# Moving the max-row and attention-sum DMAs from the SP queue to the ScalarE queue, with the SP order of reads changed to match

A Trainium2 kernel in raw Bass, reviewed for correctness before it was run.

## The reference

~~~python
import numpy as np
import jax
import jax.numpy as jnp
def _softmax(x, axis=-1):
    return jax.nn.softmax(x, axis=axis)
def _gelu(x):
    return jax.nn.gelu(x, approximate=True)
def _silu(x):
    return jax.nn.silu(x)
def _sigmoid(x):
    return jax.nn.sigmoid(x)
def _layernorm(x, axis=-1, eps=1e-05):
    m = jnp.mean(x, axis=axis, keepdims=True)
    v = jnp.var(x, axis=axis, keepdims=True)
    return (x - m) / jnp.sqrt(v + eps)
def _scatter_add(tgt, idx, src, axis=0):
    return tgt.at[idx].add(src)
def _segment_sum(src, seg, n):
    return jax.ops.segment_sum(src, seg, n)
kernel_name = 'mk_flamingo_gated_d1_seqx_r8_fb990f'
def setup_inputs(seed: int=0):
    np.random.seed(seed)
    _w = jnp.asarray
    def _rec_inputs():
        import jax
        import jax.numpy as jnp
        _rk = jax.random.key(seed)
        x = 7.22e-05 + 1 * jax.random.normal(jax.random.fold_in(_rk, 1), (32, 64, 256), jnp.float32)
        _lenS = 64 - jax.random.randint(jax.random.fold_in(_rk, 7), (32,), 0, max(1, 64 // 4) + 1, jnp.int32)
        _lenS2 = 64 - jax.random.randint(jax.random.fold_in(_rk, 8), (32,), 0, max(1, 64 // 4) + 1, jnp.int32)
        _ctx_2048P = jax.random.normal(jax.random.fold_in(_rk, 11), (32, 16, 256), jnp.float32)
        _ctx_2048c = jax.random.dirichlet(jax.random.fold_in(_rk, 511), 0.3 * jnp.ones((16,), jnp.float32), (32, 64))
        _ctx_2048t = jnp.einsum('bsk,bkd->bsd', _ctx_2048c, _ctx_2048P)
        _ctx_2048t = _ctx_2048t * jax.lax.rsqrt(jnp.mean(jnp.square(_ctx_2048t)) + 1e-12) * 0.953939
        ctx_2048 = 4.13588e-05 + 0.999923 * (_ctx_2048t + 0.3 * jax.random.normal(jax.random.fold_in(_rk, 611), (32, 64, 256), jnp.float32))
        _g = jax.random.normal(jax.random.fold_in(_rk, 9001), (2, 1), jnp.float32)
        _g = jnp.sign(_g) * jnp.maximum(jnp.abs(_g), 1.0) + (_g == 0) * 1.0
        g_xattn = _g[0]
        g_ffn = _g[1]
        return (x, ctx_2048, g_xattn, g_ffn)
    x, ctx_2048, g_xattn, g_ffn = _rec_inputs()
    def _L0_xattn_setup():
        import jax, jax.numpy as jnp
        import numpy as np
        N_HEAD = 8
        key = jax.random.key(seed)
        k1, k2, k3 = jax.random.split(key, 3)
        B, D, L = (4, 128, 256)
        q = jax.random.normal(k1, (B, D, L), dtype=jnp.float32)
        k = jax.random.normal(k2, (B, D, L), dtype=jnp.float32)
        v = jax.random.normal(k3, (B, D, L), dtype=jnp.float32)
        gamma = jnp.ones((), dtype=jnp.float32)
        return {'q': q, 'k': k, 'v': v, 'gamma': gamma}
    _L0_xattn_all = _L0_xattn_setup()
    _L0_xattn_in = {k: v for k, v in _L0_xattn_all.items() if k in ('gamma',)}
    del _L0_xattn_all
    def _L0_ffn_setup():
        import jax, jax.numpy as jnp
        import numpy as np
        ALPHA = 1.702
        LIMIT = 7.0
        TOP_K = 4
        B, S, H = (1, 128, 256)
        E, D = (16, 256)
        key = jax.random.key(seed)
        ks = jax.random.split(key, 7)
        s = 0.02
        return {'hidden_states': jax.random.normal(ks[0], (B, S, H), dtype=jnp.float32), 'router_weight': jax.random.normal(ks[1], (E, H), dtype=jnp.float32) * s, 'router_bias': jax.random.normal(ks[2], (E,), dtype=jnp.float32) * s, 'gate_up_proj': jax.random.normal(ks[3], (E, H, 2 * D), dtype=jnp.float32) * s, 'gate_up_proj_bias': jax.random.normal(ks[4], (E, 2 * D), dtype=jnp.float32) * s, 'down_proj': jax.random.normal(ks[5], (E, D, H), dtype=jnp.float32) * s, 'down_proj_bias': jax.random.normal(ks[6], (E, H), dtype=jnp.float32) * s}
    _L0_ffn_all = _L0_ffn_setup()
    _L0_ffn_in = {k: v for k, v in _L0_ffn_all.items() if k in ('router_weight', 'router_bias', 'gate_up_proj', 'gate_up_proj_bias', 'down_proj', 'down_proj_bias')}
    del _L0_ffn_all
    return {'x': x, 'ctx_2048': ctx_2048, 'g_xattn': g_xattn, 'g_ffn': g_ffn, 'L0_xattn_gamma': _L0_xattn_in['gamma'], 'L0_ffn_router_weight': _L0_ffn_in['router_weight'], 'L0_ffn_router_bias': _L0_ffn_in['router_bias'], 'L0_ffn_gate_up_proj': _L0_ffn_in['gate_up_proj'], 'L0_ffn_gate_up_proj_bias': _L0_ffn_in['gate_up_proj_bias'], 'L0_ffn_down_proj': _L0_ffn_in['down_proj'], 'L0_ffn_down_proj_bias': _L0_ffn_in['down_proj_bias']}
def reference(x, ctx_2048, g_xattn, g_ffn, L0_xattn_gamma, L0_ffn_router_weight, L0_ffn_router_bias, L0_ffn_gate_up_proj, L0_ffn_gate_up_proj_bias, L0_ffn_down_proj, L0_ffn_down_proj_bias):
    import jax
    import jax.numpy as jnp
    def _L0_xattn_ref(q, k, v, gamma):
        import jax, jax.numpy as jnp
        import numpy as np
        N_HEAD = 8
        B, Dq, Lq = q.shape
        Dv, Lk = (v.shape[-2], v.shape[-1])
        h = N_HEAD
        dq = Dq // h
        dv = Dv // h
        qh = q.reshape(B, h, dq, Lq)
        kh = k.reshape(B, h, dq, Lk)
        vh = v.reshape(B, h, dv, Lk)
        scale = 1.0 / jnp.sqrt(jnp.asarray(dq, dtype=q.dtype))
        qk = jnp.einsum('bhdq,bhdl->bhql', qh, kh) * scale
        sm = jax.nn.softmax(qk, axis=-1)
        ret = jnp.einsum('bhql,bhdl->bhdq', sm, vh)
        ret = ret.reshape(B, Dv, Lq)
        return gamma * ret
    def _L0_ffn_ref(hidden_states, router_weight, router_bias, gate_up_proj, gate_up_proj_bias, down_proj, down_proj_bias):
        import jax, jax.numpy as jnp
        import numpy as np
        ALPHA = 1.702
        LIMIT = 7.0
        TOP_K = 4
        B, S, H = (1, 128, 256)
        E, D = (16, 256)
        batch, seq, hdim = hidden_states.shape
        x = hidden_states.reshape(-1, hdim)
        T = x.shape[0]
        logits = x @ router_weight.T + router_bias
        top_val, top_idx = jax.lax.top_k(logits, TOP_K)
        top_val = jax.nn.softmax(top_val, axis=-1)
        router_scores = jnp.zeros_like(logits).at[jnp.arange(T)[:, None], top_idx].set(top_val)
        gate_up = jnp.einsum('th,ehd->etd', x, gate_up_proj) + gate_up_proj_bias[:, None, :]
        gate = gate_up[..., ::2]
        up = gate_up[..., 1::2]
        gate = jnp.minimum(gate, LIMIT)
        up = jnp.clip(up, -LIMIT, LIMIT)
        glu = gate * jax.nn.sigmoid(gate * ALPHA)
        out = jnp.einsum('etd,edh->eth', (up + 1.0) * glu, down_proj) + down_proj_bias[:, None, :]
        out = out * router_scores.T[:, :, None]
        out = out.sum(axis=0)
        return out.reshape(batch, seq, hdim)
    x = x + jnp.tanh(g_xattn[0]) * _L0_xattn_ref(_layernorm(x, axis=-1), ctx_2048, ctx_2048, L0_xattn_gamma)
    x = x + jnp.tanh(g_ffn[0]) * _L0_ffn_ref(_layernorm(x, axis=-1), L0_ffn_router_weight, L0_ffn_router_bias, L0_ffn_gate_up_proj, L0_ffn_gate_up_proj_bias, L0_ffn_down_proj, L0_ffn_down_proj_bias)
    return x
_drawn_inputs = setup_inputs
def setup_inputs(seed=0):
    import zlib
    import numpy as np
    out = dict(_drawn_inputs(seed))
    spreads = {}
    factors = {'L0_ffn_router_weight': 2.862,
     'L0_ffn_router_bias': 25.836,
     'L0_ffn_gate_up_proj_bias': 34.473,
     'L0_ffn_down_proj_bias': 7.615}
    for name, (base, spread) in spreads.items():
        noise = np.random.default_rng([zlib.crc32(name.encode()), seed]).standard_normal(out[name].shape)
        drawn = base * np.exp(spread * noise) if base else spread * noise
        out[name] = jnp.asarray(drawn.astype(out[name].dtype))
    for name, factor in factors.items():
        out[name] = (out[name] * factor).astype(out[name].dtype)
    return out
~~~

## The kernel before

This version passed the check below.

Parts that the change does not touch are left out, as marked.

~~~python
from contextlib import ExitStack
import concourse.bass as bass
from concourse import mybir
F32 = mybir.dt.float32
BF16 = mybir.dt.bfloat16
U32 = mybir.dt.uint32
I32 = mybir.dt.int32
ALU = mybir.AluOpType
ACT = mybir.ActivationFunctionType
AX = mybir.AxisListType
IndexOnAxis = bass.IndirectOffsetOnAxis
P = 128
EPS = 1e-5
ALPHA = 1.702
LIMIT = 7.0
HEADS = 8
TOPK = 4
MROW = 96
MB_PARTS = 3
def flamingo_gated_kernel(nc, x, ctx_in, g_xattn, g_ffn, gamma, router_w, router_b,
                          gate_up, gate_up_b, down, down_b, out):
    NB, CH, L = x.shape
    DH = CH // HEADS
    E, H, F2 = gate_up.shape
    D = F2 // 2
    TOK = NB * CH
    NT = TOK // P
    PAIRS = 2 * HEADS
    HC = H // P
    SCALE = float(DH) ** -0.5
    NPROD = 6
    STK = NPROD * DH
    REGION = P + TOK
    ROWS = E * REGION + P
    YSLOTS = 12
    PW = H + E
    MT = TOK * TOPK // P + E
    MWORDS = MT // 4 + 1
    SKIP = 2 * TOK * TOPK
# ... lines 40 to 43 left out
    stacks = nc.dram_tensor("stacks", [NT, 2 * NPROD, P, L], BF16, kind="Internal").ap()
    att_raw = nc.dram_tensor("att_raw", [NB * 2, P, L], F32, kind="Internal").ap()
    rden_dram = nc.dram_tensor("rden_dram", [NB * HEADS, L], F32, kind="Internal").ap()
    xd = nc.dram_tensor("xd", [ROWS, PW], F32, kind="Internal").ap()
    yd = nc.dram_tensor("yd", [TOPK * TOK, H], F32, kind="Internal").ap()
    with ExitStack() as stack:
        def sb(name, shape, dt):
            return stack.enter_context(nc.sbuf_tensor(name, shape, dt))
        def sem(name):
            return stack.enter_context(nc.semaphore(name))
        bank = [stack.enter_context(nc.psum_tensor(f"bank{i}", [P, 512], F32)) for i in range(8)]
        S1, ST = bank[0:2], bank[2:4]
        PV, MVB, HB, RB = bank[4:8]
        GU, XTB, ATB, YB = bank[0:2], bank[2], bank[3], bank[4:6]
# ... lines 58 to 62 left out
        cv = area[:, 512:1024].rearrange("p (s l) -> p s l", s=2)
        stk = area[:, 4096:12288].bitcast(BF16).rearrange("p (s two j l) -> p s two j l", s=4, two=2, j=HEADS)
        bias_dn = area[:, 0:E * H].rearrange("p (e f) -> p e f", e=E)
        bias_gu = area[:, E * H:E * H + E * F2].rearrange("p (e f) -> p e f", e=E)
        work = sb("work", [P, 7680], F32)
        prob = work[:, 0:4096].rearrange("p (s l) -> p s l", s=HEADS)
        vt = work[:, 4096:5120].rearrange("p (s c j v) -> p s c j v", s=2, c=2, j=PAIRS)
        osb = work[:, 5120:5632]
        qf = work[:, 5632:5888]
        kr = work[:, 5888:6144]
        parts = work[:, 6144:7680].bitcast(BF16).rearrange("p (s n l) -> p s n l", s=2, n=2 * MB_PARTS)
        Q3, Q2, Q1, K1, K2, K3 = range(6)
        xt = work[:, 0:4 * PW].rearrange("p (s f) -> p s f", s=4)
# ... lines 76 to 96 left out
        mrem = sb("mrem", [P, 2, PAIRS], F32)
        mpart = sb("mpart", [P, 2, MB_PARTS, PAIRS], BF16)
        mT = sb("mT", [MB_PARTS * PAIRS, 2, P], BF16)
        nat = sb("nat", [P, 2, L], F32)
        den = sb("den", [P, 2, 32], F32)
# ... lines 102 to 147 left out
        names = """passed x_in small_in w_in bias_in consts gates_ready wr_T wr_ready
            stats1 var1 var2 rstd1 q_ready k1_ready q1_ready kr_ready rem_ready k2_ready q2_ready split_ready stats1_link
            scores scores_T max_ready exp_ready pv_ready mpart_ready mpart_link m_T m_T_copied
            v_T v_T_copied o_copied rden_ready x1_ready x1_link stats2 stats2_link rstd2 h_ready h_T
            h_T_copied logits route_link route1 ranks route2 scattered counts table_link tile_rows_ready tile_rows_T table_ready stacks_set zpay_set late_link late_consts
            x_T x_T_copied gu_ready act_T act_T_copied y_ready y_copied biased gate_ready sig_ready act_link
            act_ready dest_ready wts_link wts_ready exp_w fin_ready rd_out zero_in x_in_late setup_link sum_link pow_link""".split()
        S = {n: sem(n) for n in names}
        parts_out = [sem(f"parts_out{i}") for i in range(2)]
        stk_in = [sem(f"stk_in{i}") for i in range(4)]
        mrow_in = [sem(f"mrow_in{i}") for i in range(4)]
        cs_in = [sem(f"cs_in{i}") for i in range(2)]
        cv_in = [sem(f"cv_in{i}") for i in range(2)]
        o_out = sem("o_out")
        nat_in = [sem(f"nat_in{i}") for i in range(2)]
        rdb_in = sem("rdb_in")
# ... lines 164 to 168 left out
        class Step:
            def __init__(self, half, odd):
                self.half, self.odd, self.loop = half, odd, not isinstance(half, int)
            def on(self, lag):
                return self.loop or 0 <= 2 * self.half + self.odd - lag < NT
            def tile(self, lag):
                a, odd = divmod(self.odd - lag, 2)
                return 2 * self.half + 2 * a + odd, self.half + a, odd
            def least(self, v, small):
                return self.loop or v >= small
        LAST = NT + 5
# ... lines 180 to 187 left out
        def wait(eng, step, s, v):
            if step.least(v, 1):
                eng.wait_ge(s, v)
        def settle(eng):
            eng.sem_inc(S["passed"], 1)
        def chain(eng, s, per, u):
            count = [0]
            def link(ins):
                count[0] += 1
                assert count[0] <= per
                ins.then_inc(s, 1)
                eng.wait_ge(s, u * per + count[0])
            return link
        def chunk_loop(eng, body):
            for i in range(-1, 4):
                body(i // 4, i % 4)
            with eng.Fori(1, MT // 4 - 1) as quarter:
                for r in range(4):
                    body(quarter, r)
            for i in range(MT - 4, MT + 2):
                body(i // 4, i % 4)
        def etile(quarter, r, lag):
            a, slot = divmod(r - lag, 4)
            i = 4 * quarter + 4 * a + slot
            return i, quarter + a, slot, (not isinstance(i, int)) or 0 <= i < MT
        def tile_rows(rows, u):
            return rows[bass.ds(P * u, P)].rearrange("(a d) l -> d a l", d=DH)
        def experts_of(eng, quarter):
            held_word = eng.value_load(tab_word[0:1, bass.ds(quarter, 1)], min_val=0, max_val=2 ** 24 - 1)
            return lambda k: (held_word >> (4 * (k + 2))) & (E - 1)
        block = stack.enter_context(nc.Block())
        @block.sync
        def _(sp):
            for t in range(2):
                sp.dma_start(xs[:, t], tile_rows(x_rows, t)).then_inc(S["x_in"], 16)
            sp.dma_start(cs[:, 0], tile_rows(ctx_rows, 0)).then_inc(cs_in[0], 16)
            sp.dma_start(gates[:, 0:1], g_xattn.rearrange("(a b) -> a b", a=1).to_broadcast([P, 1])).then_inc(S["small_in"], 16)
            sp.dma_start(gates[:, 1:2], g_ffn.rearrange("(a b) -> a b", a=1).to_broadcast([P, 1])).then_inc(S["small_in"], 16)
            sp.dma_start(gates[:, 2:3], gamma.to_broadcast([P, 1])).then_inc(S["small_in"], 16)
            sp.dma_start(br[:], router_b.rearrange("(a e) -> a e", a=1).to_broadcast([P, E])).then_inc(S["small_in"], 16)
            sp.dma_start(wr_nat[:], router_w).then_inc(S["small_in"], 16)
            def stack_read(s, u, uh, r, b):
                sp.wait_ge(parts_out[r], 48 * (uh + 1))
                settle(sp)
                wait(sp, s, S["scores_T"], PAIRS * (u - 2) + HEADS * (b + 1))
                settle(sp)
                src = stacks[bass.ds(u, 1)].rearrange("o (two i) (d a) l -> (o i d) two a l", two=2, a=PAIRS)
                slot = 2 * r + b
                sp.dma_start(stk[0:STK, slot], src[:, :, HEADS * b:HEADS * (b + 1)]).then_inc(stk_in[slot], 16)
            def bias_load(to, rows, four):
                some = slice(4 * four, 4 * four + 4)
                sp.dma_start(to[:, some], rows[some].unsqueeze(0).to_broadcast([P, 4, rows.shape[1]])).then_inc(S["bias_in"], 16)
            def slot_bias(slot):
                sp.wait_ge(S["scores_T"], HEADS * (2 * NT - 3 + slot))
                bias_load(bias_gu, gate_up_b, slot)
            def max_rows(s, b):
                n = 2 * s.tile(0)[0] + b - 1
                slot = (2 * s.odd + b - 1) % 4
                sp.wait_ge(S["m_T_copied"], n + 1)
                sp.dma_start(stk[MROW:MROW + MB_PARTS, slot, 0], mT[:, (b - 1) % 2]).then_inc(mrow_in[slot], 16)
            def sums_out(s, b):
                n = 2 * s.tile(0)[0] + b - 3
                sp.wait_ge(S["o_copied"], n + 1)
                settle(sp)
                sp.dma_start(att_raw[bass.ds(2 * n, 2)].rearrange("a p l -> p a l"),
                             osb[:].rearrange("p (a l) -> p a l", a=2)).then_inc(o_out, 16)
            def body(s):
                t = None if s.loop else 2 * s.half + s.odd
                if s.on(3):
                    u, uh, r = s.tile(3)
                    sp.wait_ge(S["rden_ready"], u + 1)
                    settle(sp)
                    to = rden_dram[bass.ds(16 * u, 16)].rearrange("a (s i) -> (a s) i", s=8)
                    sp.dma_start(to, rden[:, r]).then_inc(S["rd_out"], 16)
                if s.on(0):
                    stack_read(s, *s.tile(0), 1)
                if s.on(-2) and (s.loop or t > -2):
                    u, uh, r = s.tile(-2)
                    wait(sp, s, S["rem_ready"], u - 1)
                    settle(sp)
                    sp.dma_start(cs[:, r], tile_rows(ctx_rows, u)).then_inc(cs_in[r], 16)
                if s.on(1):
                    max_rows(s, 0)
                if t == NT:
                    slot_bias(1)
                if s.on(-1):
                    u, uh, r = s.tile(-1)
                    wait(sp, s, S["v_T"], u - 1)
                    settle(sp)
                    sp.dma_start(cv[:, r], ctx_rows[bass.ds(P * u, P)]).then_inc(cv_in[r], 16)
                    sp.wait_ge(S["split_ready"], u + 1)
                    settle(sp)
                    to = stacks[bass.ds(u, 1)].rearrange("o n p l -> p (o n) l")
                    for first, step, part, n in ((1, 2, Q3, 6), (2, 4, Q1, 3), (0, 4, Q2, 3)):
                        sp.dma_start(to[:, first:first + step * (n - 1) + 1:step],
                                     parts[:, r, part:part + n]).then_inc(parts_out[r], 16)
                if s.on(2):
                    sums_out(s, 0)
                if t == NT - 1:
                    bias_load(bias_dn, down_b, 2)
                if s.on(3):
                    u, uh, r = s.tile(3)
                    sp.wait_ge(S["rd_out"], 16 * (u + 1))
                    settle(sp)
                    wait(sp, s, S["x1_ready"], u)
                    settle(sp)
                    src = rden_dram[bass.ds(16 * u, 16)].unsqueeze(0).to_broadcast([DH, 16, L])
                    sp.dma_start(rdb[:], src).then_inc(rdb_in, 16)
                if s.on(-1):
                    if t == -1:
                        sp.wait_ge(S["stacks_set"], 2)
                    stack_read(s, *s.tile(-1), 0)
                if s.on(2):
                    u, uh, r = s.tile(2)
                    sp.wait_ge(o_out, 32 * (u + 1))
                    settle(sp)
                    src = att_raw[bass.ds(4 * u, 4)].rearrange("a (j r) l -> r (a j) l", r=32)
                    wait(sp, s, S["rden_ready"], u - 1)
                    settle(sp)
                    sp.dma_start(den[:, r], src[DH].rearrange("a (s i) -> a s i", s=8)).then_inc(nat_in[r], 16)
                    wait(sp, s, S["x1_ready"], u - 1)
                    settle(sp)
                    sp.dma_start(nat[:, r], src[0:DH]).then_inc(nat_in[r], 16)
                if t == NT:
                    bias_load(bias_dn, down_b, 0)
                if t == NT + 1:
                    slot_bias(3)
                if s.on(0):
                    max_rows(s, 1)
                    expert = s.tile(0)[0]
                    sp.dma_start(wgu[:, expert], gate_up[expert].rearrange("(c p) f -> p c f", p=P)).then_inc(S["w_in"], 16)
                if s.on(1):
                    sums_out(s, 1)
                if s.on(0):
                    sp.dma_start(wdn[:, expert], down[expert].rearrange("(c p) f -> p c f", p=P)).then_inc(S["w_in"], 16)
                if t in range(4):
                    sp.wait_ge(S["zpay_set"], 1)
                    to = xd[4 * t * REGION:4 * (t + 1) * REGION].rearrange("(e r) f -> r e f", e=4)
                    sp.dma_start(to[0:P], zpay[:].unsqueeze(1).to_broadcast([P, 4, PW])).then_inc(S["zero_in"], 16)
                if t == 4:
                    sp.dma_start(xd[E * REGION:ROWS], zpay[:]).then_inc(S["zero_in"], 16)
                if t == NT - 2:
                    bias_load(bias_dn, down_b, 1)
                if t == NT - 1:
                    bias_load(bias_dn, down_b, 3)
                    slot_bias(0)
                if t == NT:
                    slot_bias(2)
            for t in range(2, NT):
                sp.dma_start(xs[:, t], tile_rows(x_rows, t)).then_inc(S["x_in_late"], 16)
            steps(sp, body)
            sp.wait_ge(S["tile_rows_ready"], 1)
            sp.wait_ge(S["zero_in"], 16 * (E // 4 + 1))
            for r in range(2):
                sp.wait_ge(sc_out[r], 16 * TOPK * NT // 2)
            def expert_loads(quarter, r):
                i, iq, slot, on = etile(quarter, r, -1)
                if on:
                    if not isinstance(iq, int) or iq >= 1:
                        sp.wait_ge(S["x_T"], i - 3)
                        sp.wait_ge(S["dest_ready"], i - 3)
                    row = sp.value_load(tab_row[0:1, bass.ds(i, 1)], min_val=0, max_val=ROWS - P)
                    sp.dma_start(xt[:, slot], xd[bass.ds(row, P)]).then_inc(xt_in[slot], 16)
            chunk_loop(sp, expert_loads)
            for r in range(4):
                sp.wait_ge(y_out[r], 16 * (MT // 4))
            yv = yd.rearrange("(k t p) f -> t p k f", k=TOPK, p=P)
            for u in range(YSLOTS):
                sp.dma_start(yk[:, u], yv[u]).then_inc(yk_in[u], 16)
            for u in range(NT):
                sp.wait_ge(S["fin_ready"], u + 1)
                if u + YSLOTS < NT:
                    sp.dma_start(yk[:, u], yv[u + YSLOTS]).then_inc(yk_in[u], 16)
                sp.dma_start(tile_rows(out_rows, u), xs[:, u]).then_inc(fin_out, 16)
            sp.wait_ge(fin_out, 16 * NT)
        @block.gpsimd
        def _(pool):
            link = chain(pool, S["setup_link"], 12, 0)
            link(nc.gpsimd.memset(zpay[:, 0:H], 0.0))
            nc.gpsimd.memset(zpay[:, H:PW].bitcast(U32), SKIP).then_inc(S["zpay_set"], 1)
            link(nc.gpsimd.memset(ident[:], 0.0))
            link(nc.gpsimd.affine_select(out=ident[:], in_=ident[:], compare_op=ALU.not_equal, fill=1.0, base=0,
                                         pattern=[[-1, P]], channel_multiplier=1))
            link(nc.gpsimd.tensor_copy(identb[:], ident[:]))
            link(nc.gpsimd.memset(ones[:], 1.0))
# ... lines 373 to 384 left out
            def late_consts():
                nc.gpsimd.memset(stk[:, :, 0].bitcast(F32), 0.0).then_inc(S["stacks_set"], 1)
                nc.gpsimd.memset(etab[:], 0.0)
                nc.gpsimd.memset(upto[:], 1.0)
# ... lines 389 to 393 left out
            def rstd(rs, u, r, got, done):
                pool.wait_ge(got, u + 1)
                settle(pool)
                nc.gpsimd.tensor_tensor(rs[:, r, 1:2], rs[:, r, 0:1], minus_half[:], ALU.pow).then_inc(done, 1)
            def max_parts(s, b):
                n = 2 * s.tile(0)[0] + b
# ... lines 400 to 402 left out
                wait(pool, s, S["m_T"], n - 1)
                settle(pool)
                link(nc.gpsimd.tensor_copy(mpart[:, b, 0], mx[:, b]))
                link(nc.gpsimd.tensor_tensor(mrem[:, b], mx[:, b], mpart[:, b, 0], ALU.subtract))
                settle(pool)
                link(nc.gpsimd.tensor_copy(mpart[:, b, 1], mrem[:, b]))
                nc.gpsimd.tensor_tensor(mpart[:, b, 2], mrem[:, b], mpart[:, b, 1], ALU.subtract).then_inc(S["mpart_ready"], 1)
            def scatter_rows(s, choices):
                u, uh, r = s.tile(5)
                pool.wait_ge(S["route2"], u + 1)
                settle(pool)
                for k in choices:
                    nc.gpsimd.indirect_dma_start(out=xd, out_offset=IndexOnAxis(slots[:, r, k:k + 1], 0),
                                                 in_=pay[:, r], in_offset=None).then_inc(sc_out[r], 16)
            def body(s):
                if not s.loop and 2 * s.half + s.odd == -1:
                    late_consts()
                if s.on(1):
                    max_parts(s, -1)
                if s.on(4):
                    u, uh, r = s.tile(4)
# ... lines 424 to 426 left out
                if s.on(-2):
                    u, uh, r = s.tile(-2)
# ... lines 429 to 433 left out
                if s.on(3):
                    u, uh, r = s.tile(3)
# ... lines 436 to 440 left out
                if s.on(-2):
                    u, uh, r = s.tile(-2)
# ... lines 443 to 446 left out
                if s.on(-2):
                    u, uh, r = s.tile(-2)
                    pool.wait_ge(S["k2_ready"], u + 1)
                    nc.gpsimd.tensor_tensor(parts[:, r, K3], kr[:], parts[:, r, K2], ALU.subtract)
                    pool.wait_ge(S["q2_ready"], u + 1)
                    nc.gpsimd.tensor_tensor(parts[:, r, Q3], qf[:], parts[:, r, Q2], ALU.subtract).then_inc(S["split_ready"], 1)
                if s.on(5):
                    scatter_rows(s, (2, 3))
            steps(pool, body)
            def scatter(quarter, r):
                i, iq, slot, on = etile(quarter, r, 2)
                if on:
                    pool.wait_ge(S["y_copied"], i + 1)
                    settle(pool)
                    nc.gpsimd.indirect_dma_start(out=yd, out_offset=IndexOnAxis(idxc[:, slot:slot + 1], 0),
                                                 in_=ysb[:, slot], in_offset=None, bounds_check=TOPK * TOK - 1,
                                                 oob_is_err=False).then_inc(y_out[slot], 16)
            chunk_loop(pool, scatter)
        @block.scalar
        def _(act_e):
            act_e.wait_ge(S["small_in"], 80)
            nc.scalar.activation(gates[:, 0:2], gates[:, 0:2], ACT.Tanh).then_inc(S["gates_ready"], 1)
            act_e.wait_ge(S["wr_T"], 1)
            nc.scalar.copy(wr[:], HB[:, 0:HC * E].rearrange("p (c e) -> p c e", c=HC)).then_inc(S["wr_ready"], 1)
            def body(s):
                for b in range(2):
                    for j in range(HEADS):
                        if s.on(1):
                            u = s.tile(1)[0]
                            n = PAIRS * u + HEADS * b + j
                            act_e.wait_ge(S["scores_T"], n + 1)
                            wait(act_e, s, S["pv_ready"], 2 * (2 * u + b - 1) + j // 4 + 1)
                            nc.scalar.activation(prob[:, j], ST[j % 2][:], ACT.Exp, scale=SCALE).then_inc(S["exp_ready"], 1)
                        at = HEADS * b + j
                        if s.on(-2):
                            u, uh, r = s.tile(-2)
                            if at == 5:
                                act_e.wait_ge(cs_in[r], 16 * (uh + 1))
                                wait(act_e, s, parts_out[r], 48 * uh)
                                wait(act_e, s, S["split_ready"], u)
                                nc.scalar.copy(parts[:, r, K1], cs[:, r]).then_inc(S["k1_ready"], 1)
                            if at == 10:
                                act_e.wait_ge(S["q_ready"], u + 1)
                                nc.scalar.copy(parts[:, r, Q1], qf[:]).then_inc(S["q1_ready"], 1)
                            if at == 9:
                                act_e.wait_ge(S["kr_ready"], u + 1)
                                nc.scalar.copy(parts[:, r, K2], kr[:]).then_inc(S["k2_ready"], 1)
                            if at == 13:
                                act_e.wait_ge(S["rem_ready"], u + 1)
                                nc.scalar.copy(parts[:, r, Q2], qf[:]).then_inc(S["q2_ready"], 1)
                        if at == 8 and s.on(0):
                            t, th, r = s.tile(0)
                            act_e.wait_ge(S["v_T"], t + 1)
                            wait(act_e, s, S["pv_ready"], 4 * (t - 1))
                            nc.scalar.copy(vt[:, r, :, :, 0:DH],
                                           HB[:, 0:2 * P].rearrange("p (c j v) -> p c j v", c=2, j=PAIRS)).then_inc(S["v_T_copied"], 1)
                        if j == 4 and (s.on(0) if b else s.on(1)):
                            n = 2 * s.tile(0)[0] + b - 1
                            rm = (b - 1) % 2
                            slot = (2 * s.odd + b - 1) % 4
                            act_e.wait_ge(S["m_T"], n + 1)
                            wait(act_e, s, mrow_in[(slot - 2) % 4], 16 * ((s.half if 2 * s.odd + b - 1 >= 0 else s.half - 1) + (1 if slot >= 2 else 0)))
                            nc.scalar.copy(mT[:, rm], MVB[0:MB_PARTS * PAIRS, 0:P // 2].bitcast(BF16)).then_inc(S["m_T_copied"], 1)
                        if j == 3 and (s.on(1) if b else s.on(2)):
                            n = 2 * s.tile(0)[0] + b - 3
                            act_e.wait_ge(S["pv_ready"], 2 * (n + 1))
                            wait(act_e, s, o_out, 16 * n)
                            nc.scalar.copy(osb[:], PV[:]).then_inc(S["o_copied"], 1)
                        if at == 7 and s.on(4):
                            u = s.tile(4)[0]
                            act_e.wait_ge(S["h_T"], u + 1)
                            wait(act_e, s, S["logits"], u)
                            nc.scalar.copy(hT[:], HB[:, 2 * P:4 * P].rearrange("p (c q) -> p c q", c=HC)).then_inc(S["h_T_copied"], 1)
            steps(act_e, body)
            act_e.wait_ge(S["wts_link"], 1)
            nc.scalar.activation(wts[:], wts[:], ACT.Exp).then_inc(S["exp_w"], 1)
            def expert_act(quarter, r):
                i, iq, slot, on = etile(quarter, r, -1)
                if on:
                    act_e.wait_ge(S["x_T"], i + 1)
                    if not isinstance(i, int) or i >= 2:
                        act_e.wait_ge(S["gu_ready"], i - 1)
                    nc.scalar.copy(xT[:, slot % 2], XTB[:, 0:H]).then_inc(S["x_T_copied"], 1)
                i, iq, slot, on = etile(quarter, r, 0)
                if on:
                    act_e.wait_ge(S["gate_ready"], i + 1)
                    if not isinstance(i, int) or i >= 2:
                        act_e.wait_ge(S["act_ready"], i - 1)
                    nc.scalar.activation(glu[:, slot % 2], gub[:, slot % 2, :, 0], ACT.Sigmoid, scale=ALPHA).then_inc(S["sig_ready"], 1)
                i, iq, slot, on = etile(quarter, r, 1)
                if on:
                    act_e.wait_ge(S["act_T"], i + 1)
                    if not isinstance(i, int) or i >= 2:
                        act_e.wait_ge(S["y_ready"], i - 1)
                    nc.scalar.copy(actT[:, slot % 2], ATB[:, 0:D]).then_inc(S["act_T_copied"], 1)
            chunk_loop(act_e, expert_act)
        @block.vector
        def _(dve):
            nc.vector.memset(PV[:], 0.0)
            nc.vector.memset(stk[:, :, 1].bitcast(U32), 0xBF80BF80).then_inc(S["stacks_set"], 1)
            dve.wait_ge(S["consts"], 1)
            dve.wait_ge(S["gates_ready"], 1)
            nc.vector.tensor_tensor(gates[:, 2:3], gates[:, 0:1], gates[:, 2:3], ALU.mult).then_inc(S["gates_ready"], 1)
            dve.wait_ge(S["gates_ready"], 2)
            def route(s, at):
                u, uh, r = s.tile(4)
                if s.on(4):
                    done = 10 * u
                    if at == 10:
                        dve.wait_ge(S["logits"], u + 1)
                        nc.vector.tensor_tensor(lg[:], RB[:, 0:E], br[:], ALU.add).then_inc(S["route_link"], 1)
                    if at == 11:
                        dve.wait_ge(S["route_link"], done + 1)
                        settle(dve)
                        nc.vector.max(best[:], lg[:]).then_inc(S["route_link"], 1)
                    if at == 12:
                        dve.wait_ge(S["route_link"], done + 2)
                        nc.vector.tensor_copy(top[:, bass.ds(u, 1)], best[:].unsqueeze(1))
                        nc.vector.max_index(tidx[:], best[:], lg[:]).then_inc(S["route_link"], 1)
                        dve.wait_ge(S["route_link"], done + 3)
                        nc.vector.tensor_copy(tidf[:], tidx[:, 0:TOPK]).then_inc(S["route_link"], 1)
# ... lines 568 to 580 left out
                u, uh, r = s.tile(5)
                if s.on(5):
                    done = 10 * u + 8
                    if at == 0:
                        dve.wait_ge(S["route_link"], done)
                        settle(dve)
                        nc.vector.tensor_scalar(pay[:, r, H:PW].bitcast(U32), dst[:], tok_f[:, bass.ds(u, 1)], None, ALU.add)
                    if at == 2:
                        dve.wait_ge(S["ranks"], u + 1)
# ... lines 590 to 598 left out
            def body(s):
                for at in range(PAIRS):
                    b, j = divmod(at, HEADS)
                    if s.on(0):
                        t = s.tile(0)[0]
# ... lines 604 to 608 left out
                    if s.on(4) and at == 0:
                        u, uh, r = s.tile(4)
                        dve.wait_ge(S["x1_ready"], u + 1)
                        nc.vector.bn_stats(st2[:], xs[:, u]).then_inc(S["stats2_link"], 1)
                    if s.on(4) and at == 1:
                        u, uh, r = s.tile(4)
                        dve.wait_ge(S["stats2_link"], u + 1)
                        settle(dve)
                        nc.vector.bn_aggr(mv2[:, r], st2[:]).then_inc(S["stats2"], 1)
                    if s.on(-2) and at == 5:
                        u, uh, r = s.tile(-2)
# ... lines 620 to 623 left out
                    if s.on(-2) and at == 6:
                        u, uh, r = s.tile(-2)
                        dve.wait_ge(S["stats1_link"], u + 1)
                        settle(dve)
                        nc.vector.bn_aggr(mv1[:, r], st1[:]).then_inc(S["stats1"], 1)
                    if s.on(4) and at == 2:
                        u, uh, r = s.tile(4)
                        dve.wait_ge(S["stats2"], u + 1)
                        nc.vector.tensor_scalar(rs2[:, r, 0:1], mv2[:, r, 1:2], EPS, None, ALU.add).then_inc(S["var2"], 1)
                    if s.on(-2) and at == 7:
                        u, uh, r = s.tile(-2)
                        dve.wait_ge(S["stats1"], u + 1)
                        nc.vector.tensor_scalar(rs1[:, r, 0:1], mv1[:, r, 1:2], EPS, None, ALU.add).then_inc(S["var1"], 1)
                    if s.on(4) and at == 4:
                        u, uh, r = s.tile(4)
# ... lines 639 to 642 left out
                    if s.on(-2) and at == 9:
                        u, uh, r = s.tile(-2)
# ... lines 645 to 648 left out
                    if s.on(2) and at == 13:
                        u, uh, r = s.tile(2)
# ... lines 651 to 653 left out
                    if s.on(2) and at == 14:
                        u, uh, r = s.tile(2)
# ... lines 656 to 699 left out
            def expert_dve(quarter, r):
# ... lines 701 to 704 left out
                if on:
                    e = turn["expert"](r)
                    dve.wait_ge(xt_in[slot], 16 * (iq + 1))
                    if not isinstance(i, int) or i >= 4:
                        dve.wait_ge(y_out[slot], 16 * iq)
                    nc.vector.tensor_copy(idxc[:, slot:slot + 1], xt[:, slot, bass.ds(e + H, 1)].bitcast(U32)).then_inc(S["dest_ready"], 1)
                    dve.wait_ge(S["gu_ready"], i + 1)
                    link = chain(dve, S["act_link"], 2, i)
# ... lines 713 to 730 left out
            for u in range(0, NT, 2):
                for k in range(TOPK):
                    for v in (u, u + 1):
                        if k == 0:
                            dve.wait_ge(yk_in[v % YSLOTS], 16 * (v // YSLOTS + 1))
                        else:
                            dve.wait_ge(S["sum_link"], 3 * u + 2 * (k - 1) + (v - u) + 1)
                        ins = nc.vector.scalar_tensor_tensor(xs[:, v], yk[:, v % YSLOTS, k], wts[:, v, k:k + 1],
                                                             xs[:, v], ALU.mult, ALU.add)
                        ins.then_inc(S["sum_link"] if k < TOPK - 1 else S["fin_ready"], 1)
        @block.tensor
        def _(pe):
# ... lines 743 to 748 left out
            def value_product(s, n, lag, b, quad, c):
                u, uh, r = s.tile(lag)
                if c == 0:
                    pe.wait_ge(S["exp_ready"], HEADS * n + 4 * quad + 4)
                    if quad == 0:
                        wait(pe, s, S["o_copied"], n)
                        pe.wait_ge(S["v_T_copied"], u + 1)
                for jj in range(4):
# ... lines 757 to 762 left out
            def body(s):
                t = s.tile(0)[0]
                for at in range(PAIRS):
                    b, j = divmod(at, HEADS)
                    if s.on(1):
                        u, uh, r = s.tile(1)
                        slot = 2 * r + b
                        n = PAIRS * u + at
                        if j == 0:
                            pe.wait_ge(mrow_in[slot], 16 * (uh + 1))
                        wait(pe, s, S["exp_ready"], n - 1)
                        for c in range(2):
                            ins = nc.tensor.matmul(ST[j % 2][:, c * L:(c + 1) * L],
                                                   stk[0:MROW + MB_PARTS, slot, 1, j, c * P:(c + 1) * P],
                                                   stk[0:MROW + MB_PARTS, slot, 0, j], start=True, stop=True)
                        ins.then_inc(S["scores_T"], 1)
                    if s.on(0):
                        t, th, r = s.tile(0)
# ... lines 781 to 784 left out
                        for c in range(2):
                            ins = nc.tensor.matmul(S1[j % 2][:, c * L:(c + 1) * L],
                                                   stk[0:MROW, slot, 0, j, c * P:(c + 1) * P],
                                                   stk[0:MROW, slot, 1, j], start=True, stop=True)
                        ins.then_inc(S["scores"], 1)
                    if at == 1 and s.on(5):
                        u, uh, r = s.tile(5)
# ... lines 792 to 794 left out
                    if at == 1 and s.on(0):
                        t, th, r = s.tile(0)
# ... lines 797 to 800 left out
                        ins.then_inc(S["v_T"], 1)
                    if j == 3 and (s.on(0) if b else s.on(1)):
                        n = 2 * t + b - 1
                        pe.wait_ge(S["mpart_ready"], n + 1)
                        wait(pe, s, S["m_T_copied"], n)
                        settle(pe)
                        nc.tensor.transpose(MVB[0:MB_PARTS * PAIRS, 0:P // 2].bitcast(BF16),
                                            mpart[:, (b - 1) % 2].rearrange("p s j -> p (s j)"),
                                            identb[:]).then_inc(S["m_T"], 1)
                    if at == 6 and s.on(4):
                        u, uh, r = s.tile(4)
# ... lines 812 to 816 left out
                    if at == 9 and s.on(4):
                        u = s.tile(4)[0]
# ... lines 819 to 823 left out
                    if j in (1, 2):
                        lag = 1 if b else 2
                        if s.on(lag):
                            value_product(s, 2 * t + b - 3, lag, (b - 3) % 2, 1, j - 1)
                    if j in (5, 6) and s.on(1):
                        value_product(s, 2 * t + b - 2, 1, b, 0, j - 5)
            steps(pe, body)
# ... lines 831 to 878 left out
_INS = ["x", "ctx_2048", "g_xattn", "g_ffn", "L0_xattn_gamma", "L0_ffn_router_weight", "L0_ffn_router_bias",
        "L0_ffn_gate_up_proj", "L0_ffn_gate_up_proj_bias", "L0_ffn_down_proj", "L0_ffn_down_proj_bias"]
def kernel(**inputs):
# ... lines 882 to 886 left out
    for name in _INS:
# ... lines 888 to 891 left out
        args.append(nc.dram_tensor(f"in_{name}", a.shape, mybir.dt.from_np(a.dtype), kind="ExternalInput").ap())
    out = nc.dram_tensor("out_x", inputs["x"].shape, F32, kind="ExternalOutput").ap()
# ... lines 894 to 897 left out
~~~

## The change

The two small transfers that follow a ScalarE copy, the row maxima into `stk` and the value sums into `att_raw`, are now issued by ScalarE itself. SP therefore no longer blocks in mid-step on `m_T_copied` and `o_copied`. The `mT` copy moves one head earlier so that it has finished by the time its DMA is issued at `j == 4`. SP also reads `den` and `nat` before the stack of the next tile, which should shorten the normalisation path.

~~~diff
--- before.py
+++ after.py
@@ -239,19 +239,8 @@
                 sp.dma_start(to[:, some], rows[some].unsqueeze(0).to_broadcast([P, 4, rows.shape[1]])).then_inc(S["bias_in"], 16)
             def slot_bias(slot):
                 sp.wait_ge(S["scores_T"], HEADS * (2 * NT - 3 + slot))
                 bias_load(bias_gu, gate_up_b, slot)
-            def max_rows(s, b):
-                n = 2 * s.tile(0)[0] + b - 1
-                slot = (2 * s.odd + b - 1) % 4
-                sp.wait_ge(S["m_T_copied"], n + 1)
-                sp.dma_start(stk[MROW:MROW + MB_PARTS, slot, 0], mT[:, (b - 1) % 2]).then_inc(mrow_in[slot], 16)
-            def sums_out(s, b):
-                n = 2 * s.tile(0)[0] + b - 3
-                sp.wait_ge(S["o_copied"], n + 1)
-                settle(sp)
-                sp.dma_start(att_raw[bass.ds(2 * n, 2)].rearrange("a p l -> p a l"),
-                             osb[:].rearrange("p (a l) -> p a l", a=2)).then_inc(o_out, 16)
             def body(s):
                 t = None if s.loop else 2 * s.half + s.odd
                 if s.on(3):
                     u, uh, r = s.tile(3)
@@ -265,10 +254,8 @@
                     u, uh, r = s.tile(-2)
                     wait(sp, s, S["rem_ready"], u - 1)
                     settle(sp)
                     sp.dma_start(cs[:, r], tile_rows(ctx_rows, u)).then_inc(cs_in[r], 16)
-                if s.on(1):
-                    max_rows(s, 0)
                 if t == NT:
                     slot_bias(1)
                 if s.on(-1):
                     u, uh, r = s.tile(-1)
@@ -280,10 +267,8 @@
                     to = stacks[bass.ds(u, 1)].rearrange("o n p l -> p (o n) l")
                     for first, step, part, n in ((1, 2, Q3, 6), (2, 4, Q1, 3), (0, 4, Q2, 3)):
                         sp.dma_start(to[:, first:first + step * (n - 1) + 1:step],
                                      parts[:, r, part:part + n]).then_inc(parts_out[r], 16)
-                if s.on(2):
-                    sums_out(s, 0)
                 if t == NT - 1:
                     bias_load(bias_dn, down_b, 2)
                 if s.on(3):
                     u, uh, r = s.tile(3)
@@ -292,12 +277,8 @@
                     wait(sp, s, S["x1_ready"], u)
                     settle(sp)
                     src = rden_dram[bass.ds(16 * u, 16)].unsqueeze(0).to_broadcast([DH, 16, L])
                     sp.dma_start(rdb[:], src).then_inc(rdb_in, 16)
-                if s.on(-1):
-                    if t == -1:
-                        sp.wait_ge(S["stacks_set"], 2)
-                    stack_read(s, *s.tile(-1), 0)
                 if s.on(2):
                     u, uh, r = s.tile(2)
                     sp.wait_ge(o_out, 32 * (u + 1))
                     settle(sp)
@@ -307,18 +288,19 @@
                     sp.dma_start(den[:, r], src[DH].rearrange("a (s i) -> a s i", s=8)).then_inc(nat_in[r], 16)
                     wait(sp, s, S["x1_ready"], u - 1)
                     settle(sp)
                     sp.dma_start(nat[:, r], src[0:DH]).then_inc(nat_in[r], 16)
+                if s.on(-1):
+                    if t == -1:
+                        sp.wait_ge(S["stacks_set"], 2)
+                    stack_read(s, *s.tile(-1), 0)
                 if t == NT:
                     bias_load(bias_dn, down_b, 0)
                 if t == NT + 1:
                     slot_bias(3)
                 if s.on(0):
-                    max_rows(s, 1)
                     expert = s.tile(0)[0]
                     sp.dma_start(wgu[:, expert], gate_up[expert].rearrange("(c p) f -> p c f", p=P)).then_inc(S["w_in"], 16)
-                if s.on(1):
-                    sums_out(s, 1)
                 if s.on(0):
                     sp.dma_start(wdn[:, expert], down[expert].rearrange("(c p) f -> p c f", p=P)).then_inc(S["w_in"], 16)
                 if t in range(4):
                     sp.wait_ge(S["zpay_set"], 1)
@@ -499,9 +481,9 @@
                             act_e.wait_ge(S["v_T"], t + 1)
                             wait(act_e, s, S["pv_ready"], 4 * (t - 1))
                             nc.scalar.copy(vt[:, r, :, :, 0:DH],
                                            HB[:, 0:2 * P].rearrange("p (c j v) -> p c j v", c=2, j=PAIRS)).then_inc(S["v_T_copied"], 1)
-                        if j == 4 and (s.on(0) if b else s.on(1)):
+                        if j == 3 and (s.on(0) if b else s.on(1)):
                             n = 2 * s.tile(0)[0] + b - 1
                             rm = (b - 1) % 2
                             slot = (2 * s.odd + b - 1) % 4
                             act_e.wait_ge(S["m_T"], n + 1)
@@ -511,8 +493,19 @@
                             n = 2 * s.tile(0)[0] + b - 3
                             act_e.wait_ge(S["pv_ready"], 2 * (n + 1))
                             wait(act_e, s, o_out, 16 * n)
                             nc.scalar.copy(osb[:], PV[:]).then_inc(S["o_copied"], 1)
+                        if j == 4:
+                            if s.on(0) if b else s.on(1):
+                                n = 2 * s.tile(0)[0] + b - 1
+                                slot = (2 * s.odd + b - 1) % 4
+                                act_e.wait_ge(S["m_T_copied"], n + 1)
+                                act_e.dma_start(stk[MROW:MROW + MB_PARTS, slot, 0], mT[:, (b - 1) % 2]).then_inc(mrow_in[slot], 16)
+                            if s.on(1) if b else s.on(2):
+                                n = 2 * s.tile(0)[0] + b - 3
+                                act_e.wait_ge(S["o_copied"], n + 1)
+                                act_e.dma_start(att_raw[bass.ds(2 * n, 2)].rearrange("a p l -> p a l"),
+                                                osb[:].rearrange("p (a l) -> p a l", a=2)).then_inc(o_out, 16)
                         if at == 7 and s.on(4):
                             u = s.tile(4)[0]
                             act_e.wait_ge(S["h_T"], u + 1)
                             wait(act_e, s, S["logits"], u)
~~~

## The check

The check is the build for the chip, then a run in the instruction-level simulator with its race detector on. The run must end, and the outputs must be finite and agree with the reference within bounds. The ways it can end:

A. it passes
B. a data race: two accesses to the same memory (SBUF, PSUM or DRAM) that nothing orders, a PSUM bank conflict among them
C. a semaphore race: a wait that different increments can meet, or an increment or clear that is not ordered with a wait and can change what the wait sees
D. deadlock or hang: instructions wait on each other for ever, whether the build finds the cycle, the simulator stops, or the run times out
E. NaN or inf turns up in an output or on the way
F. wrong values: finite, but they differ from the reference by more than the check allows
G. a read of memory that was never written or still holds another tile's data, or an access out of bounds
H. the build refuses the kernel: no space, an operand or instruction that the hardware rules do not allow, or a check of the builder such as low-precision accumulation
I. the chip stops the program with an error

## The review, before the run

Sizes: NB=32, CH=64, DH=8, NT=16, STK=48, MROW=96. The stack reads fill rows 0–47 of a slot and the max rows fill 96–98, so the two kinds of DMA never overlap.

**Deadlock, the main risk.** ScalarE now blocks on `m_T` at `j == 3`, ahead of the `osb` copy and the exp at `j == 4`.
- PE reaches its transpose at `j == 3` needing `exp_ready` only up to two heads back. The value products at `j` = 1, 2 use the previous half, whose exps are all issued.
- The quad-0 product waits on `o_copied`, but only at `j == 5`, after the transpose.
- `mpart_ready` for n=2t comes from the maxima of heads 0–7 of step t. Pool's visible waits on ScalarE are `k2_ready` (at 9) and `q2_ready` (at 13). The second `max_parts` call is left out of the listing, but it must precede the `q2_ready` wait or the old order (copy at 12) would already have hung. No handoff other than the exp at 12 and the `osb` copy lies between the old and new places, and neither feeds the maxima.
- PE at step t+1, at=8, waits for `mrow_in` of (t, b=1). ScalarE issues that DMA at step t+1, at=4, so there is no cycle.
- SP now waits `o_out >= 32*(u+1)`, u=t-2, before `stack_read` of tile t+1. The last sum needed is n=2t-3, copied at at=3 and sent at at=4 of step t. That needs only stacks already read. `x1_ready >= t-3` concerns tile t-4. Neither needs tile t+1.

**Trips.** Max rows: b=1 under `on(0)`, b=0 under `on(1)`. Sums: b=1 under `on(1)`, b=0 under `on(2)`. These match the removed calls. For t=0, b=1: n=0, slot 0. For t=1, b=0: n=1, slot 1. Each tile still gives 32 on `o_out`.

**`mT`.** The DMA waits `m_T_copied >= n+1`, ScalarE's own completion. The rewrite two halves later waits on `mrow_in[(slot - 2) % 4]`. The count works out to h' or h'+1 completions, as before.

**`osb` and `o_out`.** Copy n waits `o_out >= 16*n`, so only one sum DMA is in flight. No partial count from a later DMA can satisfy an earlier wait, the hazard the Trainium skill's "DMA: Bandwidth & Descriptors" page describes. SP reads `att_raw` only after both halves have landed.

**`stk` rows 96–98.** Earlier PE reads of the slot precede the write, because ScalarE waited on `scores_T` for each of those exps. The initial memsets precede it through `stacks_set`, the SP stack read, `stk_in`, PE, DVE, Pool and `m_T`. `slot_bias` later overwrites the slot after `scores_T`, whose matmuls waited on `mrow_in`.

**Edges lost on SP.** `cs` keeps `rem_ready`, `cv` keeps `v_T`, `stk` keeps `parts_out` and `scores_T`, `rdb` keeps `rd_out` and `x1_ready`, and `den`/`nat` keep `rden_ready`/`x1_ready`. The bias load for piece 2 at t=NT-1 lost the `o_copied` wait ahead of it. It covers area columns 2048–3071, where the visible code places neither `cs`, `cv` nor `stk`. Piece 0 still follows the `o_out` wait.

**PSUM.** The `MVB` read still sits between `m_T` and `m_T_copied`. Doing it earlier weakens no order towards PE. The `PV` read still waits on `pv_ready`.

**Build.** ScalarE may issue hardware DMAs, per the same skill page. Shapes and access patterns are unchanged. The sum DMA loses its `settle` between a symbolic wait and a dynamic DRAM address. `settle` only increments `passed`, and no visible code waits on that.

**Numerics.** The same bytes move. No value or dtype changes.

The place that deserves the least trust is the `j == 3`/`j == 4` block on ScalarE: the earlier `m_T` wait, and the dynamic `att_raw` DMA without `settle`.

Chances: A 84%, B 4%, C 2%, D 5%, E 0.5%, F 1%, G 1%, H 2%, I 0.5%.

Forecast: A

## The result

The version passed the check.

## Which parts matter

Each of these was run through the same check:

- the change without its part at lines 243 to 253 (from `def max_rows(s, b):`) of the kernel before: passed the check
- the change without its part at lines 503 to 515 (from `if j == 4 and (s.on(0) if b else s.on(1)):`) of the kernel before: deadlocked ("DeadlockException: Deadlock detected! / simulate(): machine quiescent with 17 timeline(s) still parked — deadlock: /   core 0 I-1008: parked on SemWait { wait: SyncWait { sync_type: semaphore, id: 114, ant_name: Some("k1_ready"), wait_mode: sem_ge_imm, wait_value: Some(4), wait_reg: None }, receive_overhead_ns: 35 }")

## Why

The pass rests on three things: every moved DMA keeps its explicit wait on its copy, ScalarE reaches it early enough, and SP's new order asks for nothing later in the program.

**Copy before DMA.** ScalarE writes `mT` and `osb`, then its queue reads them. `act_e.wait_ge(S["m_T_copied"], n + 1)` and `act_e.wait_ge(S["o_copied"], n + 1)` hold each DMA until ScalarE's own copy has completed. Without these waits, program order alone would have to order a copy before a DMA (not run).

**Reuse of the buffers.** `wait(act_e, s, o_out, 16 * n)` lets copy n start only when all n earlier sum DMAs have landed, so one is in flight at a time. For `mT`, the expression on `mrow_in[(slot - 2) % 4]` gives nothing for n=0 and n=1, 16 on slot 0 for n=2, and 16 on slot 1 for n=3. That is DMA n-2 each time, two halves earlier in ScalarE's own order, so ScalarE never waits for a DMA it has yet to issue.

**Max rows before the scores.** PE needs the b=1 rows of tile t-1 at at=8 of step t: `pe.wait_ge(mrow_in[slot], 16 * (uh + 1))`. ScalarE issues that DMA at at=4 of the same step, before its exp at at=8. Issued after that exp, it would stand behind a wait on `scores_T`, which PE raises only after `mrow_in` (not run).

**The earlier `mT` copy.** At `j == 3` the copy has moved ahead of the `osb` copy at that head and the exp at `j == 4`. PE's transpose at `j == 3` needs visible exps only up to two heads back. Its quad-0 product, which waits on `o_copied`, begins at `j == 5`.

**SP's order.** When `on(3)` holds, the `rden` store has already waited `rden_ready >= t-2`, and the `rdb` read has waited `x1_ready >= t-3`. The `den` and `nat` waits ask for `rden_ready >= t-3` and `x1_ready >= t-3`, so they add nothing. The one wait newly ahead of the b=0 `stack_read` is `o_out >= 32*(t-1)`. Its last DMA leaves ScalarE at at=4 of step t, and the last products it needs run at at=1 and 2 of that step. PE's visible score matmuls up to there read stacks of tiles t and earlier.

**The runs.** Keeping `max_rows` and `sums_out` only keeps two definitions that nothing calls, so that pass says little. Leaving out the ScalarE part removes the only issuer of both DMAs:

- PE, step 1, at=0: the wait `mrow_in[0] >= 16` stands before the first increment of `scores_T`.
- ScalarE, step 1, at=0: the exp's wait `scores_T >= 1` stands before the `k1_ready` copy at `at == 5`.
- No printed code increments `mrow_in[0]`, so PE stops there, and ScalarE waits for PE.

`k1_ready` rises once in each of steps -2, -1, 0 and 1. The fourth increment is the one ScalarE never reaches, which fits the reported wait for 4. This is a missing increment, not a cycle. The message does not name the parked engine, and the line with that wait is left out.

**Not settled.** No run isolates the `j == 3` move, the SP reorder, or the missing `settle`. The waits of Pool and DVE ahead of `mpart_ready` are partly left out. No timing is shown, so the intended gain is unproved.

## On a chip

The pass does not show whether ScalarE loses more time to issuing and waiting than SP gains; no timing is shown. The Trainium skill's page "DMA: Bandwidth & Descriptors" says DMAs from all issuing engines share the same 16 DMA engines, so the move adds no DMA bandwidth; what it can save is time spent issuing and waiting on SP's queue. It also says a semaphore's intermediate value does not tell which bytes have landed; the visible waits on `o_out` and `mrow_in` ask for multiples of 16, and the code allows one sum DMA in flight.

## The review in hindsight

The forecast was right. The deciding step was placing the max-row DMA in ScalarE's order against PE's wait: "ScalarE issues that DMA at step t+1, at=4, so there is no cycle", together with the trip counts matched against the removed calls. The run without the ScalarE part deadlocked, which fits PE's dependence on the `mrow_in` increments.

One argument was looser than it needed to be. On the SP reorder, the review closed the `x1_ready` wait by saying it "concerns tile t-4", which leans on Pool code that is left out. The visible SP code closes it alone: when `on(3)` holds, the `rdb` read earlier in the same step already waits for the same value t-3, and the `rden` store has already waited for more than the `den` read asks. Only the `o_out` wait was new ahead of the stack read. The missing `settle` was flagged as doubtful, and the pass shows it was not needed for this check.

## What to carry to other kernels

When a DMA moves to another issuing engine, check that the old call and the new one change together: leaving out the new issuer here left a semaphore with no increment and stopped the machine. Then place the DMA in the new engine's order against every wait that its completion feeds, and keep the wait on the producing copy even when the same engine made it. When a wait moves ahead of another instruction, first look for an earlier wait on the same queue that already asks for as much; only what remains can add a new dependency.
